# A change to a kernel

A Trainium2 kernel in raw Bass. Each change is traced through the code before it is run; then its result is given, and at the end why.

## The inputs

From the reference program:

~~~python
kernel_name = 'mk_gnn_ffn_d1_gnn_r32_0107b0'
~~~

The reference program's inputs, by name, type and shape:

~~~text
x: float32 [625, 256]
src: int32 [20000]
dst: int32 [20000]
L0_gnn_W0: float32 [512, 256]
L0_gnn_b0: float32 [256]
L0_gnn_W1: float32 [512, 256]
L0_gnn_b1: float32 [256]
L0_gnn_W2: float32 [512, 256]
L0_gnn_b2: float32 [256]
L0_gnn_Wf: float32 [1024, 256]
L0_gnn_bf: float32 [256]
L0_ffn_Wg: float32 [256, 8]
L0_ffn_bg: float32 [8]
L0_ffn_W1: float32 [8, 256, 512]
L0_ffn_b1: float32 [8, 512]
L0_ffn_W2: float32 [8, 512, 256]
L0_ffn_b2: float32 [8, 256]
~~~

## The kernel

This version passes the check below. Parts that the changes do not touch are left out, as marked.

~~~python
import concourse.bass as bass
from concourse import mybir
from contextlib import ExitStack
import numpy as np
NODES = 625
EDGES = 20000
D = 256
LEVELS = 3
EXPERTS = 8
HID = 512
EPS = 1e-5
P = 128
NT = -(-NODES // P)
NPAD = NT * P
LAST = NODES - (NT - 1) * P
KC = D // P
HC = HID // P
EP = 125
ET = EDGES // EP
EH = 2
# ... lines 21 to 27 left out
PANES = 4
# ... lines 29 to 38 left out
def chunks_before(u):
    return chunks_of(u)[0][0] if u < UNITS else CHUNKS
def turn_of_chunk(k):
    return 0 if k < UNROLL else 1 + (k - UNROLL) // (2 * UNROLL)
WD = 36
GRING = 2
# ... lines 45 to 51 stand in the diff
WARM_DEGREE, WARM_NORM, WARM_GATE, WARM_ROUTE, WARM_GATHER = 10, 12, 4, 10, 24
MAX_TILES = (2 * NODES + EXPERTS * (P - 1)) // P
MAX_PAIRS = MAX_TILES // 2
SLOT_TILES = 2 * (MAX_PAIRS + 2)
SPARE = NODES
FIXED = -(-2 * NODES // P)
AHEAD = 5
assert FIXED % 4 == 2 and SPARE + P <= NPAD + P
def build(nc, x, src, dst, W, B, Wf, bf, Wg, bg, W1, b1, W2, b2, out):
# ... lines 61 to 64 left out
    AX = mybir.AxisListType
    ds = bass.ds
    ctx = ExitStack()
    with ctx:
        def sb(name, shape, dt, scope=ctx):
            return scope.enter_context(nc.sbuf_tensor(name, shape, dt))
        def sem(name):
            return ctx.enter_context(nc.semaphore(name))
# ... lines 73 to 76 left out
        x_sb = sb("x_sb", [P, NT, D], f32)
        x1_sb = sb("x1_sb", [P, NT, D], f32)
        ident = sb("ident", [P, P], f32)
        ones_sq = sb("ones_sq", [P, P], f32r)
        ones_bf = sb("ones_bf", [P, P], bf16)
# ... lines 82 to 90 left out
        x2_rows = nc.dram_tensor("x2_rows", (NPAD + P, D), f32, kind="Internal").ap()
        count_lo = sb("count_lo", [P, P], i16)
        count_key = sb("count_key", [P, NT, max(TURN_W)], i16)
        gnn = ExitStack()
# ... lines 95 to 115 stand in the diff
        ys_lo = sb("ys_lo", [P, NT, D], f32r, gnn)
        xn = x1_sb
# ... lines 118 to 197 left out
        bank = [ctx.enter_context(nc.psum_tensor(f"bank{i}", [P, 512], f32)) for i in range(2)]
        cnt_ps = ctx.enter_context(nc.psum_tensor("cnt_ps", [P, 1024], f32))
        bank += [cnt_ps[:, 0:512], cnt_ps[:, 512:1024]]
        bank += [ctx.enter_context(nc.psum_tensor("bank4", [P, 512], f32))]
        g_ps = [ctx.enter_context(nc.psum_tensor(f"g_ps{i}", [P, 512], f32)) for i in range(3)]
        def g_tile(t):
            return g_ps[t // 2][:, (t % 2) * D:(t % 2) * D + D]
# ... lines 205 to 212 left out
        consts = sem("consts")
# ... lines 214 to 217 left out
        b_ready = sem("b_ready")
        ffn_consts = sem("ffn_consts")
        vec = sem("vec")
# ... lines 221 to 251 left out
        rstd_rough = sem("rstd_rough")
        newton_done = sem("newton_done")
# ... lines 254 to 261 stand in the diff
        meta_ready = sem("meta_ready")
        a_added = sem("a_added")
# ... lines 264 to 271 stand in the diff
        ys_hi_done = sem("ys_hi_done")
        ys_ready = sem("ys_ready")
        z_done = sem("z_done")
        g_done = sem("g_done")
        x1_ready = sem("x1_ready")
# ... lines 277 to 290 left out
        x_got = [sem(f"x_got{b}") for b in range(FIXED + 2)]
        x_t_done = sem("x_t_done")
        scattered = sem("scattered")
# ... lines 294 to 300 left out
        y_ready = sem("y_ready")
        experts_ready = sem("experts_ready")
# ... lines 303 to 316 stand in the diff
        def xn_bank(i):
            (a, b) = HALVES[Z_OUT[i][0]]
# ... lines 319 to 329 stand in the diff
        def pairs(eng):
            return eng.value_load(pairs_i[0:1, 0:1], min_val=0, max_val=MAX_PAIRS - FIXED // 2)
        def odd_tile(eng):
            return eng.value_load(pairs_i[0:1, 1:2], min_val=0, max_val=1)
        def first_experts(kind):
            _, ids = nc.values_load_multi_w_load_instructions(
# ... lines 336 to 370 left out
        def _(sp):
            def load_weights(l):
                if l < LEVELS:
                    sp.dma_start(w_stage[:, 0:2, :, :],
                                 W[l].rearrange("(h k p) d -> p h k d", h=2, k=KC)).then_inc(w_in[l], 16)
                sp.dma_start(w_stage[:, 2, :, :],
                             Wf[l * D:(l + 1) * D, :].rearrange("(k p) d -> p k d", k=KC)).then_inc(w_in[l], 16)
            sp.dma_start(dst_nat[:], dst.rearrange("(q j e) -> q j e", j=EH, e=EP)).then_inc(dst_in, 16)
            sp.dma_start(src_nat[:], src.rearrange("(q j e) -> q j e", j=EH, e=EP)).then_inc(src_in, 16)
            sp.wait_ge(x_zeroed, 1)
            sp.dma_start(x_sb[:, 0:NT - 1, :], x_rows).then_inc(x_in, 16)
            sp.dma_start(x_sb[0:LAST, NT - 1, :], x[(NT - 1) * P:NODES, :]).then_inc(x_in, 16)
            load_weights(0)
            sp.wait_ge(b_zeroed, 1)
# ... lines 385 to 390 stand in the diff
                sp.dma_start(w1_sb[:, e, :, :], W1[e].rearrange("(k p) h -> p k h", k=KC)).then_inc(ffn_w_in, 16)
                sp.dma_start(w2_sb[:, e, :, :], W2[e].rearrange("(k p) d -> p k d", k=HC)).then_inc(ffn_w_in, 16)
            for l in range(1, LEVELS + 1):
                sp.wait_ge(w_split, l)
                load_weights(l)
            sp.wait_ge(x1_ready, NT)
            sp.dma_start(out[0:(NT - 1) * P, :].rearrange("(t p) d -> p t d", p=P), x1_sb[:, 0:NT - 1, :])\
                .then_inc(x1_stored, 16)
            sp.dma_start(out[(NT - 1) * P:NODES, :], x1_sb[0:LAST, NT - 1, :]).then_inc(x1_stored, 16)
            sp.dma_start(out[SPARE:, :], x1_sb[:, 0, :]).then_inc(x1_stored, 16)
            for e in range(EXPERTS):
# ... lines 402 to 408 stand in the diff
            def chain(ins):
                n[0] += 1
                ins.then_inc(pool_chain, 1)
                pool.wait_ge(pool_chain, n[0])
            pool.memset(x_sb[:, NT - 1, :], 0.0).then_inc(x_zeroed, 1)
            chain(pool.memset(ident[:], 0.0))
            pool.affine_select(out=ident[:], in_=ident[:], compare_op=ALU.not_equal, fill=1.0, base=0,
                               pattern=[[-1, P]], channel_multiplier=1).then_inc(consts, 1)
# ... lines 417 to 426 left out
            last.then_inc(consts, 1)
            pool.memset(ones_bf[:], 1.0).then_inc(consts, 1)
            pool.iota(steps[:], pattern=[[WD, MAX_PASSES]], base=0, channel_multiplier=0,
                      allow_small_or_imprecise_dtypes=True).then_inc(consts, 1)
            pool.memset(a_f[:], 0.0).then_inc(a_zeroed, 1)
            chain(pool.memset(tri_bf[:], 0.0))
# ... lines 433 to 441 stand in the diff
            chain(pool.tensor_tensor(newton[:], newton[:], var_eps[:], ALU.mult))
            chain(pool.tensor_scalar(newton[:], newton[:], -0.5, 1.5, ALU.mult, ALU.add))
            chain(pool.tensor_tensor(rstd[:], rstd[:], newton[:], ALU.mult))
            chain(pool.tensor_tensor(shift[:], mv[:, :, 0], rstd[:], ALU.mult))
# ... lines 446 to 463 stand in the diff
                    parts = [(0, w_stage[:, 1, :, :]), (1, w_stage[:, 0, :, :]), (2, w_stage[:, 2, :, :])]
                for i, part in parts:
                    pool.tensor_copy(w_hi[:, r, :, i * D:(i + 1) * D], part).then_inc(pool_chain, 1)
# ... lines 467 to 478 left out
            lo, hi = span_bc[0:1, 0, :], span_bc[0:1, 1, :]
# ... lines 480 to 527 left out
            more = pairs(pool)
            is_odd = odd_tile(pool)
# ... lines 530 to 538 left out
            with pool.Fori(0, more) as p:
                for h in range(2):
# ... lines 541 to 545 left out
                    pool.wait_ge(get_taken, p * 2 + (h + 1))
                    pool.sem_inc(pool_turn, 1)
# ... lines 548 to 558 stand in the diff
            act.activation(std[:], ident[:, 0:NT], ACT.Sqrt)
            act.activation(a_hi[:, 2:, :], ident[:, 0:1].unsqueeze(2).broadcast_to((P, NT - 2, AW)), ACT.Copy,
                           scale=0.0).then_inc(a_zeroed, 1)
# ... lines 562 to 565 left out
            act.wait_ge(consts, 2)
            act.copy(iota_lo[:], count_lo[:].unsqueeze(2).broadcast_to((P, P, CT))).then_inc(tables, 1)
# ... lines 568 to 576 left out
            def chunk_starts(a):
                _, starts = nc.values_load_multi_w_load_instructions(
                    base_i[0:1, a:a + 8], engines=(mybir.EngineType.Activation,), min_val=0, max_val=NODES - 1,
                    skip_runtime_bounds_check_because="the least of a chunk's node numbers, which are below NODES")
                return starts
            def write_pair(g, a, starts):
                for k in (a, a + 1):
                    act.wait_ge(pane_done, k + 1)
                    if k >= 2:
                        act.wait_ge(a_written, k - 1)
                    act.copy((a_hi, a_f)[k % 2][:, :, ds(starts[k - a], TURN_W[g])],
                             pane(k).rearrange("p (n w) -> p n w", n=NT)).then_inc(a_written, 1)
            def write_chunks(g, a, b):
                for a in range(a, b, 8):
                    starts = chunk_starts(a)
                    for k in range(a, a + 8, 2):
                        write_pair(g, k, starts[k - a:k - a + 2])
# ... lines 594 to 602 left out
            def w_upper(i):
                act.copy(w_hi[:, 0, :, i * D:(i + 1) * D], w_stage[:, (1, 0, 2)[i], :, :]).then_inc(w_hi_done, 1)
            def ht_upper(i):
                (h, c) = Z_OUT[i]
# ... lines 607 to 620 stand in the diff
            xn_row(0)
            starts = chunk_starts(16)
            for j in range(4):
                write_pair(1, 16 + 2 * j, starts[2 * j:2 * j + 2])
# ... lines 625 to 628 left out
            for j in range(4):
                write_pair(2, 24 + 2 * j, starts[2 * j:2 * j + 2])
                if j < 3:
                    w_upper(j)
            key_table(4)
            starts = chunk_starts(32)
# ... lines 635 to 653 stand in the diff
                    act.wait_ge(gen_written, turn * UNROLL + (c + 2))
                    act.wait_ge(gen_done, turn * UNROLL + (c + 1))
                    act.copy(a_f[:, :, ds(start, WD)], gen_pane(c)).then_inc(gen_written, 1)
            act.wait_ge(meta_ready, 1)
            with act.If(general(act) > 0):
                act.sem_inc(gen_written, 2)
                act.wait_ge(gen_ready, 1)
                with act.Fori(0, pass_count(act)) as v:
                    act.wait_ge(gen_base, v + 1)
                    act.sem_inc(pass_begun, 1)
                    with act.Fori(0, TURNS) as g:
# ... lines 665 to 694 stand in the diff
                act.wait_ge(xc_t_ps, i + 1)
                act.copy(xc_t[:, :, i * P:(i + 1) * P],
                         bank[i % 2][:, 0:D].rearrange("p (k s) -> p k s", k=KC)).then_inc(xc_t_ready, 1)
            act.wait_ge(newton_done, 1)
            for t in range(NT):
                act.activation(x2_hi[:, t, :], xc[:, t, :], ACT.Copy, scale=rstd[:, t:t + 1]).then_inc(x2_hi_done, 1)
            for t in range(NT):
                act.activation(x2_f[:, t, :], xc[:, t, :], ACT.Copy, scale=rstd[:, t:t + 1]).then_inc(x2_f_done, 1)
# ... lines 703 to 726 left out
            more = pairs(act)
# ... lines 728 to 736 left out
        def _(dve):
            n = [0]
            def mark(ins):
                n[0] += 1
                ins.then_inc(vec, 1)
            def wait_marked():
                dve.wait_ge(vec, n[0])
            def chain(ins):
                mark(ins)
                wait_marked()
# ... lines 747 to 769 left out
            def relative_keys(t0, c0, c1):
# ... lines 771 to 774 left out
                lo = span_bc[0:EP, 0, c0:c1].unsqueeze(2).unsqueeze(3).broadcast_to((EP, c1 - c0, n_i // EH, EH))
# ... lines 776 to 832 left out
            for i in range(3):
                dve.wait_ge(w_hi_done, i + 1)
                last = dve.tensor_tensor(w_lo[:, 0, :, i * D:(i + 1) * D], w_stage[:, (1, 0, 2)[i], :, :],
                                         w_hi[:, 0, :, i * D:(i + 1) * D].bitcast(f32), ALU.subtract)
# ... lines 837 to 839 left out
            hot_pair(12)
# ... lines 841 to 860 stand in the diff
                dve.wait_ge(a_written, ready)
                for u in range(NT):
                    dve.tensor_tensor(a_hi[:, u, COLS[h]], a_hi[:, u, COLS[h]].bitcast(f32), a_f[:, u, COLS[h]],
                                      ALU.add).then_inc(a_added, 1)
            hot_pair(13)
            hot_pair(14)
            hot_pair(15)
# ... lines 868 to 882 stand in the diff
                                  gen_span[0:EP, 0, :].unsqueeze(2).broadcast_to((EP, UNITS, CT)), ALU.subtract)
# ... lines 884 to 899 left out
            with dve.If(general(dve) > 0):
# ... lines 901 to 919 left out
                with dve.Fori(0, pass_count(dve)) as v:
                    dve.wait_ge(gen_written, v * UNITS + 2)
                    dve.sem_inc(pass_begun, 1)
                    gen_windows()
                    dve.wait_ge(gen_base, v + 1)
                    dve.sem_inc(pass_begun, 1)
                    with dve.Fori(0, TURNS) as g:
                        gen_hot_turn(v * TURNS + g, g)
                    dve.tensor_scalar(gen_span[:, 0, :], gen_span[:, 0, :], float(WD), float(NPAD),
                                      ALU.add, ALU.min).then_inc(gen_moved, 1)
                    dve.wait_ge(gen_moved, v + 1)
# ... lines 931 to 990 stand in the diff
                last = dve.bn_aggr(mv[:, t, :], stats[:, t, :])
            chain(last)
            dve.tensor_scalar(var_eps[:], mv[:, :, 1], EPS, None, ALU.add).then_inc(var_ready, 1)
            for t in range(NT):
                dve.tensor_scalar(xc[:, t, :], x1_sb[:, t, :], mv[:, t, 0:1], None, ALU.subtract).then_inc(xc_ready, 1)
# ... lines 996 to 1106 left out
            more = pairs(dve)
# ... lines 1108 to 1121 left out
        def _(pe):
            def exact3(out_, lhs, rhs, first, last):
                (lh, ll), (rh, rl) = lhs, rhs
                pe.matmul(out_, lh, rh, start=first, stop=False, skip_group_check=True)
                pe.matmul(out_, lh, rl, start=False, stop=False, skip_group_check=True)
                return pe.matmul(out_, ll, rh, start=False, stop=last, skip_group_check=True)
# ... lines 1128 to 1130 left out
            pe.wait_ge(consts, 4)
            pe.wait_ge(span_ready, 1)
            pe.matmul(span_cols(0), ones_sq[0:EQ, :].bitcast(f32), span_diag[:, 0, :], start=True, stop=True)\
                .then_inc(span_ps, 1)
            pe.wait_ge(edge_nat_done, 2)
            for a in (1, 0):
# ... lines 1137 to 1156 stand in the diff
                    pe.wait_ge(hot_made, u + 2)
                for k, i0, n_i in chunks_of(u):
                    if k >= PANES:
                        pe.wait_ge(a_written, k - PANES + 1)
                    for i in range(i0, i0 + n_i):
                        last = pe.matmul(pane(k), hot_lo[:, u % RING, :, i], hot_keys(u)[:, 0, :, i],
                                         start=i == i0, stop=i == i0 + n_i - 1, skip_group_check=True)
                    last.then_inc(pane_done, 1)
# ... lines 1165 to 1181 left out
            for i, (h, c) in enumerate(Z_OUT):
                a, b = HALVES[h]
                for t in range(a // P, b // P):
# ... lines 1185 to 1209 stand in the diff
                    pe.wait_ge(gen_written, turn * UNROLL + (c + 1))
                    if c % GRING == 0:
                        pe.wait_ge(gen_hot, turn * UNROLL + (c + GRING))
                    for i in range(CT):
                        last = pe.matmul(bank[c % 2][:, 0:NT * WD], hot_lo[:, c % GRING, :, i],
# ... lines 1215 to 1217 left out
                    pe.matmul(gen_pane(c), ident[:], a_f[:, :, ds(start, WD)], start=False, stop=True,
                              skip_group_check=True).then_inc(gen_done, 1)
# ... lines 1220 to 1232 left out
            def degrees(ones, a_t):
                for u in range(NT):
                    pe.wait_ge(a_added, NT + u + 1)
                    for cols in parts:
                        last = pe.matmul(cnt_ps[:, cols], ones, a_t[:, u, cols], start=u == 0, stop=u == NT - 1,
                                         skip_group_check=True)
                last.then_inc(cnt_done, 1)
            with pe.If(is_general > 0):
                degrees(ones_sq[:].bitcast(f32), a_f)
# ... lines 1242 to 1334 stand in the diff
                pe.wait_ge(xc_ready, t + 1)
                if t >= 2:
                    pe.wait_ge(xc_t_ready, t - 1)
                for k in range(KC):
                    last = pe.transpose(bank[t % 2][:, k * P:(k + 1) * P], xc[:, t, k * P:(k + 1) * P], ident[:])
# ... lines 1340 to 1342 left out
            for t in range(NT):
                pe.wait_ge(xc_t_ready, t + 1)
                o = bank[4][:, t * EXPERTS:(t + 1) * EXPERTS]
                for k in range(KC):
                    last = pe.matmul(o, xc_t[:, k, t * P:(t + 1) * P], wg_sb[:, k, :], start=k == 0, stop=k == KC - 1,
                                     skip_group_check=True)
# ... lines 1349 to 1352 left out
            pe.matmul(before, tri_bf[:], both_bf[:].rearrange("p t e -> p (t e)"), start=True, stop=False,
                      skip_group_check=True)
# ... lines 1355 to 1357 left out
            for t in range(NT):
                last = pe.matmul(total, ones_bf[:], both_bf[:, t, :], start=False, stop=t == NT - 1,
                                 skip_group_check=True)
# ... lines 1361 to 1415 left out
            more = pairs(pe)
# ... lines 1417 to 1449 left out
~~~

## The check

Each version is built for the chip and then run in the instruction-level simulator with its race detector on. The run must end, and the outputs must be finite and agree with the reference within bounds. A version can fail by a data race, a semaphore race, a deadlock, NaN or inf, wrong values, a read of memory that it has not written, or a refusal by the build. The simulator fills memory that was never written with NaN and refuses most reads of bytes that still belong to an earlier tile.

## Change 1, to the kernel above

~~~diff
--- before.py
+++ after.py
@@ -45,7 +45,6 @@
 AW = NPAD + WD
 MAX_PASSES = -(-NODES // WD)
 LOW = 32
-BR = LOW + LEVELS + 1
 KEY = 1024
 assert 2 * CT * EP < 4096
 assert GRING * NT * WD * CT <= RING * KSLOT
@@ -95,21 +94,22 @@
         w_stage = sb("w_stage", [P, 3, KC, D], f32, gnn)
         w_hi = sb("w_hi", [P, 2, KC, 3 * D], f32r, gnn)
         w_lo = sb("w_lo", [P, 2, KC, 3 * D], f32r, gnn)
-        b_rows = sb("b_rows", [BR, D], f32, gnn)
-        b_split = sb("b_split", [BR, D], f32r, gnn)
-        row_pick = sb("row_pick", [BR, LEVELS + 1, P], f32r, gnn)
+        b_rows = sb("b_rows", [P, D], f32, gnn)
+        b_split = sb("b_split", [P, D], f32r, gnn)
+        row_pick = sb("row_pick", [P, P], f32r, gnn)
+        row_mask = sb("row_mask", [P, LEVELS + 1], f32, gnn)
+        b0_col = sb("b0_col", [P, KC], f32, gnn)
         a_f = sb("a_f", [P, NT, AW], f32, gnn)
         a_hi = sb("a_hi", [P, NT, AW], f32r, gnn)
-        rdeg = sb("rdeg", [P, NPAD], f32, gnn)
         cnt_f = sb("cnt_f", [P, NPAD], f32, gnn)
-        cnt_r = sb("cnt_r", [BR, NPAD], f32r, gnn)
+        cnt_r = sb("cnt_r", [P, NPAD], f32r, gnn)
         diag = sb("diag", [P, NT, P], f32, gnn)
         deg_col = sb("deg_col", [P, NT], f32, gnn)
         rdeg_col = sb("rdeg_col", [P, NT], f32, gnn)
-        b_level = sb("b_level", [BR, LEVELS, D], f32r, gnn)
+        b_level = sb("b_level", [P, LEVELS - 1, D], f32r, gnn)
         ut_hi = sb("ut_hi", [P, KC, NPAD], f32r, gnn)
         ut_lo = sb("ut_lo", [P, KC, NPAD], f32r, gnn)
-        ht_f = sb("ht_f", [P, KC, NPAD], f32, gnn)
+        z0 = sb("z0", [P, KC, NPAD], f32, gnn)
         ht_hi = sb("ht_hi", [P, KC, NPAD], f32r, gnn)
         ht_lo = sb("ht_lo", [P, KC, NPAD], f32r, gnn)
         ys_hi = sb("ys_hi", [P, NT, D], f32r, gnn)
@@ -254,8 +254,11 @@
         xn_ready = sem("xn_ready")
         xn_t_done = sem("xn_t_done")
         ht_hi_done = sem("ht_hi_done")
-        ht_f_done = sem("ht_f_done")
-        h0_copied = sem("h0_copied")
+        own0_ps = sem("own0_ps")
+        own0_ready = sem("own0_ready")
+        own0_scaled = sem("own0_scaled")
+        z0_ready = sem("z0_ready")
+        x_added = sem("x_added")
         g_added = sem("g_added")
         ht_ready = sem("ht_ready")
         a_written = sem("a_written")
@@ -264,8 +267,7 @@
         cnt_done = sem("cnt_done")
         cnt_read = sem("cnt_read")
         rdeg_ready = sem("rdeg_ready")
-        rdeg_ps = sem("rdeg_ps")
-        u0_ready = sem("u0_ready")
+        b0_in = sem("b0_in")
         ut_hi_done = sem("ut_hi_done")
         ut_ready = sem("ut_ready")
         ys_done = sem("ys_done")
@@ -303,14 +305,13 @@
         row_pairs_ready = sem("row_pairs_ready")
         row_ps = sem("row_ps")
         rows_ready = sem("rows_ready")
-        all_scattered = sem("all_scattered")
         pool_turn = sem("pool_turn")
         x1_stored = sem("x1_stored")
+        all_scattered = sem("all_scattered")
         block = ctx.enter_context(nc.Block())
         x_rows = x[0:(NT - 1) * P, :].rearrange("(t p) d -> p t d", p=P)
         HALVES = [(0, 3 * P), (3 * P, NPAD)]
         Z_OUT = [(h, c) for h in range(2) for c in range(KC)]
-        Z_ORDER = (2, 3, 0, 1)
         def part(i):
             (h, c) = Z_OUT[i]
             return slice(*HALVES[h]), c
@@ -319,11 +320,11 @@
             return (bank[2], bank[3], bank[4], g_ps[0])[i][:, 0:b - a]
         def z_bank(i):
             return bank[i][:, 0:HALVES[Z_OUT[i][0]][1] - HALVES[Z_OUT[i][0]][0]]
-        def rdeg_bank(h):
-            return (bank[4][:, 0:HALVES[0][1]], g_ps[2][:, D:2 * D])[h]
-        YS_ORDER = (3, 4, 0, 1, 2)
-        def ys_bank(l, j):
-            return bank[(4, 2, 3)[j % 3] if l == 0 else (4, 0, 1)[j % 3]][:, 0:D]
+        def own0_bank(i):
+            (a, b) = HALVES[Z_OUT[i][0]]
+            return (g_ps[0], bank[4])[i % 2][:, 0:b - a]
+        def ys_bank(l, t):
+            return bank[(4, 2, 3, 2, 3)[t] if l == 0 else (4, 2, 3)[t % 3]][:, 0:D]
         COLS = [slice(0, SPLIT), slice(SPLIT, NPAD)]
         def gather_ps():
             return bank[0].rearrange("p (k s) -> p k s", k=KC)
@@ -385,6 +386,8 @@
             for i, b in enumerate(B + [bf]):
                 for row in (i, LOW + i):
                     sp.dma_start(b_rows[row:row + 1, :], b.unsqueeze(0)).then_inc(small_in, 16)
+            sp.dma_start(b0_col[:], B[0].rearrange("(k p) -> p k", k=KC), allow_slow_non_contiguous=True)\
+                .then_inc(b0_in, 16)
             sp.dma_start(wg_sb[:], Wg.rearrange("(k p) e -> p k e", k=KC)).then_inc(ffn_w_in, 16)
             sp.dma_start(bg_bc[:], bg.partition_broadcast(P)).then_inc(ffn_w_in, 16)
             for e in range(EXPERTS):
@@ -402,7 +405,13 @@
                 sp.dma_start(b1_bc[:, e, :], b1[e].partition_broadcast(P)).then_inc(ffn_b_in, 16)
             sp.dma_start(b2_bc[:], b2.rearrange("e d -> (e d)").partition_broadcast(P)
                          .rearrange("p (e d) -> p e d", e=EXPERTS)).then_inc(ffn_b_in, 16)
-            sp.wait_ge(all_scattered, 1)
+            sp.wait_ge(experts_ready, 2)
+            more = pairs(sp)
+            is_odd = odd_tile(sp)
+            for h in range(2):
+                sp.wait_ge(x_got[h], more * 16 + 16)
+            sp.wait_ge(scattered, more * 32 + is_odd * 16 + FIXED * 16)
+            sp.sem_inc(all_scattered, 1)
         @block.gpsimd
         def _(pool):
             n = [0]
@@ -433,9 +442,8 @@
             pool.affine_select(out=tri_bf[:], in_=tri_bf[:], compare_op=ALU.is_ge, fill=1.0, base=0,
                                pattern=[[-1, P]], channel_multiplier=1).then_inc(consts, 1)
             pool.wait_ge(consts, 1)
-            pool.tensor_tensor(row_pick[:], ident[0:BR, 0:LEVELS + 1].unsqueeze(2).broadcast_to((BR, LEVELS + 1, P)),
-                               ident[0:BR, LOW:LOW + LEVELS + 1].unsqueeze(2).broadcast_to((BR, LEVELS + 1, P)),
-                               ALU.add).then_inc(b_ready, 1)
+            chain(pool.tensor_tensor(row_mask[:], ident[:, 0:LEVELS + 1], ident[:, LOW:LOW + LEVELS + 1], ALU.add))
+            pool.tensor_copy(row_pick[:], row_mask[:, LEVELS:].broadcast_to((P, P))).then_inc(b_ready, 1)
             pool.wait_ge(var_ready, 1)
             pool.wait_ge(rstd_rough, 1)
             chain(pool.tensor_tensor(newton[:], rstd[:], rstd[:], ALU.mult))
@@ -446,18 +454,18 @@
             pool.tensor_scalar(shift[:], shift[:], -1.0, None, ALU.mult).then_inc(rstd_ready, 1)
             pool.wait_ge(small_in, 16 * 2 * (LEVELS + 1))
             chain(pool.tensor_copy(b_split[:], b_rows[:]))
-            pool.tensor_tensor(b_split[LOW:, :], b_rows[LOW:, :], b_split[LOW:, :].bitcast(f32), ALU.subtract)\
-                .then_inc(b_ready, 1)
+            pool.tensor_tensor(b_split[LOW:2 * LOW, :], b_rows[LOW:2 * LOW, :], b_split[LOW:2 * LOW, :].bitcast(f32),
+                               ALU.subtract).then_inc(b_ready, 1)
             pool.wait_ge(b_ready, 2)
-            for l in range(LEVELS):
-                pool.tensor_tensor(b_level[:, l, :], b_split[:].bitcast(f32),
-                                   row_pick[:, l, 0:1].bitcast(f32).broadcast_to((BR, D)), ALU.mult).then_inc(b_ready, 1)
-                pool.wait_ge(b_ready, 3 + l)
+            for l in range(1, LEVELS):
+                pool.tensor_tensor(b_level[:, l - 1, :], b_split[:].bitcast(f32),
+                                   row_mask[:, l:l + 1].broadcast_to((P, D)), ALU.mult).then_inc(b_ready, 1)
             def split_weights(l):
                 r = l % 2
                 pool.wait_ge(w_in[l], 32 if l < LEVELS else 16)
                 if l >= 2:
-                    pool.wait_ge(z_done if l - 2 < LEVELS else g_done, 4 * (l - 1))
+                    pool.wait_ge(z_done, 4 * (l - 1))
+                    pool.wait_ge(g_added, l - 1)
                 parts = [(2, w_stage[:, 2, :, :])]
                 if l < LEVELS:
                     chain(pool.tensor_tensor(w_stage[:, 0, :, :], w_stage[:, 0, :, :], w_stage[:, 1, :, :], ALU.subtract))
@@ -548,11 +556,6 @@
                     gather(h, row_get[:, h:h + 1])
             with pool.If(is_odd > 0):
                 late_scatter(more * 2 + FIXED, 0, more * 2 + 1)
-                pool.wait_ge(scattered, more * 32 + (FIXED + 1) * 16)
-            pool.wait_ge(scattered, more * 32 + FIXED * 16)
-            for h in range(2):
-                pool.wait_ge(x_got[h], more * 16 + 16)
-            pool.sem_inc(all_scattered, 1)
         @block.scalar
         def _(act):
             act.wait_ge(consts, 1)
@@ -607,14 +610,17 @@
                 act.wait_ge(xn_t_done, i + 1)
                 a, b = HALVES[h]
                 act.copy(ht_hi[:, c, a:b], xn_bank(i)).then_inc(ht_hi_done, 1)
-                act.copy(ht_f[:, c, a:b], xn_bank(i)).then_inc(h0_copied, 1)
-            def ys_upper(l, j):
-                t = j if l == 0 else YS_ORDER[j]
-                act.wait_ge(ys_done, l * NT + j + 1)
+            def own0_out(i):
+                cols, c = part(i)
+                act.wait_ge(own0_ps, i + 1)
+                act.activation(z0[:, c, cols], own0_bank(i), ACT.Identity, bias=b0_col[:, c:c + 1])\
+                    .then_inc(own0_ready, 1)
+            def ys_upper(l, t):
+                act.wait_ge(ys_done, l * NT + t + 1)
                 if l == 0:
-                    act.copy(ys_hi[:, t, :], ys_bank(l, j)).then_inc(ys_hi_done, 1)
+                    act.copy(ys_hi[:, t, :], ys_bank(l, t)).then_inc(ys_hi_done, 1)
                 else:
-                    act.activation(ys_hi[:, t, :], ys_bank(l, j), ACT.Copy, scale=rdeg_col[:, t:t + 1])\
+                    act.activation(ys_hi[:, t, :], ys_bank(l, t), ACT.Copy, scale=rdeg_col[:, t:t + 1])\
                         .then_inc(ys_hi_done, 1)
             write_chunks(1, 8, 16)
             act.wait_ge(rstd_ready, 1)
@@ -635,19 +641,32 @@
             for j in range(4):
                 write_pair(2, 32 + 2 * j, starts[2 * j:2 * j + 2])
                 ht_upper(j)
-            write_chunks(3, 40, 48)
+            def write_units(g, u):
+                starts = chunk_starts(chunks_before(u))
+                for j in range(2):
+                    write_pair(g, chunks_before(u) + 2 * j, starts[2 * j:2 * j + 2])
+                return starts[4:]
+            def write_rest(g, u, starts):
+                for j in range(2):
+                    write_pair(g, chunks_before(u) + 2 * j, starts[2 * j:2 * j + 2])
+            rest = write_units(3, 24)
+            write_rest(3, 26, rest)
             ys_upper(0, 0)
-            write_chunks(3, 48, 56)
+            rest = write_units(3, 28)
+            act.wait_ge(b0_in, 16)
             ys_upper(0, 1)
-            starts = chunk_starts(56)
-            for j in range(2):
-                write_pair(4, 56 + 2 * j, starts[2 * j:2 * j + 2])
+            own0_out(0)
+            write_rest(3, 30, rest)
             ys_upper(0, 2)
-            for j in range(2, 4):
-                write_pair(4, 56 + 2 * j, starts[2 * j:2 * j + 2])
+            rest = write_units(4, 32)
+            own0_out(1)
             ys_upper(0, 3)
-            write_chunks(4, 64, 72)
+            write_rest(4, 34, rest)
+            own0_out(2)
+            rest = write_units(4, 36)
             ys_upper(0, 4)
+            write_rest(4, 38, rest)
+            own0_out(3)
             def gen_write_turn(turn, g):
                 for c in range(UNROLL):
                     start = gen_start(act, g * UNROLL + c)
@@ -665,30 +684,19 @@
                         gen_write_turn(v * TURNS + g, g)
                 act.drain().then_inc(gen_complete, 1)
             act.wait_ge(cnt_read, 1)
-            act.copy(cnt_r[:], cnt_f[0:BR, :]).then_inc(cnt_read, 1)
-            for i in Z_ORDER:
-                cols, c = part(i)
-                act.wait_ge(u0_ready, c + 1)
-                act.copy(ut_hi[:, c, cols], ht_f[:, c, cols]).then_inc(ut_hi_done, 1)
+            act.copy(cnt_r[:], cnt_f[:]).then_inc(cnt_read, 1)
             for l in range(LEVELS):
-                for j, i in enumerate(Z_ORDER):
+                for i in range(4):
                     cols, c = part(i)
-                    if l == LEVELS - 1:
-                        continue
-                    act.wait_ge(z_done, 4 * l + j + 1)
-                    act.activation(ut_hi[:, c, cols], z_bank(i), ACT.Relu).then_inc(ut_hi_done, 1)
+                    if l == 0:
+                        act.wait_ge(z0_ready, i + 1)
+                    else:
+                        act.wait_ge(z_done, 4 * l + i + 1)
+                    act.activation(ut_hi[:, c, cols], z0[:, c, cols] if l == 0 else z_bank(i), ACT.Relu)\
+                        .then_inc(ut_hi_done, 1)
                 if l < LEVELS - 1:
-                    for j in range(NT):
-                        ys_upper(l + 1, j)
-                to = ht_hi if l < LEVELS - 1 else ut_hi
-                if l < LEVELS - 1:
-                    act.wait_ge(g_added, l + 1)
-                else:
-                    act.wait_ge(z_done, 4 * l + 2)
-                for j, i in enumerate(Z_ORDER):
-                    cols, c = part(i)
-                    act.wait_ge(ht_f_done, 4 * l + j + 1)
-                    act.copy(to[:, c, cols], ht_f[:, c, cols]).then_inc(ht_hi_done, 1)
+                    for t in range(NT):
+                        ys_upper(l + 1, t)
             act.wait_ge(var_ready, 2)
             act.activation(std[:], var_eps[:], ACT.Sqrt).then_inc(std_ready, 1)
             for i in range(NT):
@@ -841,20 +849,18 @@
             for i in range(4):
                 (a, b), c = HALVES[Z_OUT[i][0]], Z_OUT[i][1]
                 dve.wait_ge(ht_hi_done, i + 1)
-                dve.wait_ge(h0_copied, i + 1)
                 dve.tensor_tensor(ht_lo[:, c, a:b], xn_bank(i), ht_hi[:, c, a:b].bitcast(f32),
                                   ALU.subtract).then_inc(ht_ready, 1)
             dve.wait_ge(flagged, 1)
             chain(dve.tensor_reduce(meta[:], flags[:], AX.X, ALU.max))
             dve.tensor_scalar(meta_i[:], meta[:], 0.0, None, ALU.is_ge).then_inc(meta_ready, 1)
-            def ys_lower(l, j):
-                t = j if l == 0 else YS_ORDER[j]
-                dve.wait_ge(ys_hi_done, l * NT + j + 1)
+            def ys_lower(l, t):
+                dve.wait_ge(ys_hi_done, l * NT + t + 1)
                 if l == 0:
-                    dve.tensor_tensor(ys_lo[:, t, :], ys_bank(l, j), ys_hi[:, t, :].bitcast(f32),
+                    dve.tensor_tensor(ys_lo[:, t, :], ys_bank(l, t), ys_hi[:, t, :].bitcast(f32),
                                       ALU.subtract).then_inc(ys_ready, 1)
                 else:
-                    dve.scalar_tensor_tensor(ys_lo[:, t, :], ys_bank(l, j), rdeg_col[:, t:t + 1],
+                    dve.scalar_tensor_tensor(ys_lo[:, t, :], ys_bank(l, t), rdeg_col[:, t:t + 1],
                                              ys_hi[:, t, :].bitcast(f32), ALU.mult, ALU.subtract)\
                         .then_inc(ys_ready, 1)
             def add_halves(h, ready):
@@ -868,15 +874,15 @@
             ys_lower(0, 0)
             dve.wait_ge(tables, 6)
             hot_pair(16)
+            ys_lower(0, 1)
             hot_pair(17)
-            ys_lower(0, 1)
+            ys_lower(0, 2)
             add_halves(0, SPLIT_CHUNK)
-            ys_lower(0, 2)
             hot_pair(18)
+            ys_lower(0, 3)
             hot_pair(19)
-            ys_lower(0, 3)
+            ys_lower(0, 4)
             add_halves(1, CHUNKS)
-            ys_lower(0, 4)
             def gen_windows():
                 dve.tensor_tensor(edge_rel[:, 1, :].rearrange("p (c i) -> p c i", i=CT),
                                   edge_key[:].rearrange("p (c i) -> p c i", i=CT),
@@ -931,60 +937,55 @@
             dve.wait_ge(cnt_done, 1)
             dve.tensor_copy(cnt_f[:], cnt_ps[:, 0:NPAD]).then_inc(cnt_read, 1)
             dve.wait_ge(cnt_read, 1)
-            dve.wait_ge(h0_copied, 4)
-            for c in range(KC):
-                dve.tensor_tensor(ht_f[:, c, :], ht_f[:, c, :], cnt_f[:], ALU.mult).then_inc(u0_ready, 1)
-            for j, i in enumerate(Z_ORDER):
+            def scale_own0(i):
                 cols, c = part(i)
-                dve.wait_ge(ut_hi_done, j + 1)
-                dve.tensor_tensor(ut_lo[:, c, cols], ht_f[:, c, cols], ut_hi[:, c, cols].bitcast(f32),
-                                  ALU.subtract).then_inc(ut_ready, 1)
-            chain(dve.tensor_tensor(diag[:], cnt_f[:].rearrange("p (t m) -> p t m", t=NT),
-                                    ident[:].unsqueeze(1).broadcast_to((P, NT, P)), ALU.mult))
-            chain(dve.tensor_reduce(deg_col[:], diag[:], AX.X, ALU.add))
+                dve.wait_ge(own0_ready, i + 1)
+                dve.tensor_tensor(z0[:, c, cols], z0[:, c, cols], cnt_f[:, cols], ALU.mult).then_inc(own0_scaled, 1)
+            def add_gathered(i):
+                cols, c = part(i)
+                dve.wait_ge(own0_scaled, i + 1)
+                dve.wait_ge(z_done, i + 1)
+                dve.tensor_tensor(z0[:, c, cols], z0[:, c, cols], z_bank(i), ALU.add).then_inc(z0_ready, 1)
+            def ut_lower(l, i):
+                cols, c = part(i)
+                dve.wait_ge(ut_hi_done, 4 * l + i + 1)
+                dve.scalar_tensor_tensor(ut_lo[:, c, cols], z0[:, c, cols] if l == 0 else z_bank(i), 0.0,
+                                         ut_hi[:, c, cols].bitcast(f32), ALU.max, ALU.subtract).then_inc(ut_ready, 1)
+            for i in range(4):
+                scale_own0(i)
+            add_gathered(0)
+            mark(dve.tensor_tensor(diag[:], cnt_f[:].rearrange("p (t m) -> p t m", t=NT),
+                                   ident[:].unsqueeze(1).broadcast_to((P, NT, P)), ALU.mult))
+            add_gathered(1)
+            ut_lower(0, 0)
+            ut_lower(0, 1)
+            add_gathered(2)
+            wait_marked()
+            mark(dve.tensor_reduce(deg_col[:], diag[:], AX.X, ALU.add))
+            add_gathered(3)
+            ut_lower(0, 2)
+            ut_lower(0, 3)
+            wait_marked()
             chain(dve.tensor_scalar(deg_col[:], deg_col[:], 1.0, None, ALU.max))
             dve.reciprocal(rdeg_col[:], deg_col[:]).then_inc(rdeg_ready, 1)
             dve.wait_ge(rdeg_ready, 1)
-            dve.tensor_tensor(diag[:], rdeg_col[:].unsqueeze(2).broadcast_to((P, NT, P)),
-                              ident[:].unsqueeze(1).broadcast_to((P, NT, P)), ALU.mult).then_inc(rdeg_ready, 1)
-            for l in range(LEVELS):
-                if l == 0:
-                    dve.wait_ge(ut_ready, 4)
-                else:
-                    dve.wait_ge(ht_ready, 4 * (l + 1))
-                for j, i in enumerate(Z_ORDER):
-                    cols, c = part(i)
-                    if l < LEVELS - 1:
-                        dve.wait_ge(ut_hi_done, 4 * (l + 1) + j + 1)
-                        dve.scalar_tensor_tensor(ut_lo[:, c, cols], z_bank(i), 0.0, ut_hi[:, c, cols].bitcast(f32),
-                                                 ALU.max, ALU.subtract).then_inc(ut_ready, 1)
-                    else:
-                        dve.wait_ge(z_done, 4 * l + j + 1)
-                    if l == 0 and j == 0:
-                        dve.wait_ge(rdeg_ps, 1)
-                        dve.tensor_copy(rdeg[:, 0:HALVES[0][1]], rdeg_bank(0)).then_inc(rdeg_ready, 1)
-                        dve.tensor_copy(rdeg[:, HALVES[0][1]:], rdeg_bank(1)).then_inc(rdeg_ready, 1)
-                        dve.wait_ge(rdeg_ready, 4)
-                    dve.scalar_tensor_tensor(ht_f[:, c, cols], z_bank(i), 0.0, rdeg[:, cols],
-                                             ALU.max, ALU.mult).then_inc(ht_f_done, 1)
-                if l < LEVELS - 1:
-                    for j in range(NT):
-                        ys_lower(l + 1, j)
-                for j, i in enumerate(Z_ORDER):
-                    cols, c = part(i)
-                    dve.wait_ge(ht_hi_done, 4 * (l + 1) + j + 1)
-                    hi, lo = (ht_hi, ht_lo) if l < LEVELS - 1 else (ut_hi, ut_lo)
-                    dve.tensor_tensor(lo[:, c, cols], ht_f[:, c, cols], hi[:, c, cols].bitcast(f32),
-                                      ALU.subtract).then_inc(ht_ready, 1)
-            G_ORDER = (4, 0, 1, 2, 3)
-            for t in G_ORDER:
+            dve.wait_ge(g_added, 1)
+            for t in range(NT):
+                dve.tensor_tensor(x1_sb[:, t, :], g_tile(t), x_sb[:, t, :], ALU.add).then_inc(x_added, 1)
+            for l in range(1, LEVELS):
+                for t in range(NT):
+                    ys_lower(l, t)
+                for i in range(4):
+                    ut_lower(l, i)
+            dve.wait_ge(x_added, NT)
+            for t in range(NT):
                 same_bank = [u for u in range(NT) if u // 2 == t // 2]
-                dve.wait_ge(g_done, max(YS_ORDER.index(u) + 1 for u in same_bank))
-                dve.tensor_tensor(x1_sb[:, t, :], g_tile(t), x_sb[:, t, :], ALU.add).then_inc(x1_ready, 1)
-                n_x1 = G_ORDER.index(t) + 1
-                if n_x1 in (1, 3, NT):
-                    dve.wait_ge(x1_ready, n_x1)
-                    for u in G_ORDER[max(n_x1 - 2, 0):n_x1]:
+                dve.wait_ge(g_done, same_bank[-1] + 1)
+                dve.scalar_tensor_tensor(x1_sb[:, t, :], g_tile(t), rdeg_col[:, t:t + 1], x1_sb[:, t, :],
+                                         ALU.mult, ALU.add).then_inc(x1_ready, 1)
+                if t == same_bank[-1]:
+                    dve.wait_ge(x1_ready, t + 1)
+                    for u in same_bank:
                         last = dve.bn_stats(stats[:, u, :], x1_sb[:, u, :])
             chain(last)
             for t in range(NT):
@@ -1137,20 +1138,26 @@
                 for j in range(EH):
                     last = pe.transpose(bank[3 + a][0:EP, j * EQ:(j + 1) * EQ], edge_nat[:, a, j, :], ident[0:EQ, 0:EQ])
             last.then_inc(edge_t_done, 1)
-            def ys_product(l, j):
-                t = j if l == 0 else YS_ORDER[j]
-                r, cols, o = l % 2, slice(t * P, (t + 1) * P), ys_bank(l, j)
+            def ys_product(l, t):
+                r, cols, o = l % 2, slice(t * P, (t + 1) * P), ys_bank(l, t)
                 (hi, lo) = (ht_hi, ht_lo) if l == 0 else (ut_hi, ut_lo)
                 for k in range(KC):
                     last = exact3(o, (hi[:, k, cols], lo[:, k, cols]),
                                   (w_hi[:, r, k, 0:D], w_lo[:, r, k, 0:D]), k == 0, k == KC - 1)
                 last.then_inc(ys_done, 1)
-            def g_product(l, t, hi=ht_hi, lo=ht_lo):
+            def own0_product(i):
+                cols, c = part(i)
+                m = slice(D + c * P, D + (c + 1) * P)
+                for k in range(KC):
+                    last = exact3(own0_bank(i), (w_hi[:, 0, k, m], w_lo[:, 0, k, m]),
+                                  (ht_hi[:, k, cols], ht_lo[:, k, cols]), k == 0, k == KC - 1)
+                last.then_inc(own0_ps, 1)
+            def g_product(l, t, hi, lo, first=False):
                 r, cols = l % 2, slice(t * P, (t + 1) * P)
                 for k in range(KC):
                     last = exact3(g_tile(t), (hi[:, k, cols], lo[:, k, cols]),
-                                  (w_hi[:, r, k, 2 * D:], w_lo[:, r, k, 2 * D:]), False,
-                                  l == LEVELS and k == KC - 1)
+                                  (w_hi[:, r, k, 2 * D:], w_lo[:, r, k, 2 * D:]), first and t % 2 == 0 and k == 0,
+                                  l in (0, LEVELS) and k == KC - 1)
                 return last
             def sum_unit(u):
                 if u % 2 == 0:
@@ -1185,25 +1192,33 @@
                     pe.wait_ge(xn_ready, t + 1)
                     last = pe.transpose(xn_bank(i)[:, t * P - a:(t + 1) * P - a], xn[:, t, c * P:(c + 1) * P], ident[:])
                 last.then_inc(xn_t_done, 1)
-            for u in range(20, 28):
+            def sum_pair(u):
                 sum_unit(u)
+                sum_unit(u + 1)
+            for u in range(20, 28, 2):
+                sum_pair(u)
             pe.wait_ge(w_split, 1)
             pe.wait_ge(ht_ready, 4)
             ys_product(0, 0)
-            for u in range(28, 32):
-                sum_unit(u)
+            sum_pair(28)
             ys_product(0, 1)
-            for u in range(32, 34):
-                sum_unit(u)
+            own0_product(0)
+            sum_pair(30)
             ys_product(0, 2)
-            for u in range(34, 36):
-                sum_unit(u)
+            sum_pair(32)
             pe.wait_ge(ys_ready, 1)
+            own0_product(1)
+            pe.wait_ge(ys_ready, 2)
             ys_product(0, 3)
-            for u in range(36, 40):
-                sum_unit(u)
-            pe.wait_ge(ys_ready, 2)
+            sum_pair(34)
+            pe.wait_ge(own0_ready, 1)
+            own0_product(2)
+            sum_pair(36)
+            pe.wait_ge(ys_ready, 3)
             ys_product(0, 4)
+            sum_pair(38)
+            pe.wait_ge(own0_ready, 2)
+            own0_product(3)
             def gen_sum_turn(turn, g):
                 for c in range(UNROLL):
                     start = gen_start(pe, g * UNROLL + c)
@@ -1242,93 +1257,72 @@
             with pe.Else():
                 degrees(ones_sq[:], a_hi)
             pe.wait_ge(a_written, CHUNKS)
-            pe.wait_ge(b_ready, 2 + LEVELS)
-            for t in range(NT):
-                pe.matmul(g_tile(t), row_pick[:, LEVELS, :], b_split[:], start=t % 2 == 0, stop=False,
-                          skip_group_check=True)
-            for t in range(NT):
-                last = g_product(0, t)
-            last.then_inc(g_added, 1)
-            def gathered_sum(l, i, y_parts, a_t, first, last):
+            def gathered_sum(i, y_parts, a_t, first):
                 cols, c = part(i)
                 m = slice(c * P, (c + 1) * P)
                 for u in range(NT):
                     for y in y_parts:
                         step = pe.matmul(z_bank(i), y[:, u, m], a_t[:, u, cols],
                                          start=first and u == 0 and y is y_parts[0],
-                                         stop=last and u == NT - 1 and y is y_parts[-1], skip_group_check=True)
-                if last:
-                    step.then_inc(z_done, 1)
-            def own_part(l, i, bias, cnt, first, last):
+                                         stop=u == NT - 1 and y is y_parts[-1], skip_group_check=True)
+                step.then_inc(z_done, 1)
+            def own_part(l, i, bias, cnt):
                 cols, c = part(i)
                 m = slice(c * P, (c + 1) * P)
-                pe.matmul(z_bank(i), bias[:, l, m], cnt[:, cols], start=first, stop=False, skip_group_check=True)
+                pe.matmul(z_bank(i), bias[:, l - 1, m], cnt[:, cols], start=True, stop=False, skip_group_check=True)
                 for k in range(KC):
-                    step = exact3(z_bank(i), (w_hi[:, l % 2, k, D + c * P:D + (c + 1) * P],
-                                              w_lo[:, l % 2, k, D + c * P:D + (c + 1) * P]),
-                                  (ut_hi[:, k, cols], ut_lo[:, k, cols]), False, last and k == KC - 1)
-                if last and c == KC - 1:
-                    step.then_inc(z_done, KC)
+                    exact3(z_bank(i), (w_hi[:, l % 2, k, D + c * P:D + (c + 1) * P],
+                                       w_lo[:, l % 2, k, D + c * P:D + (c + 1) * P]),
+                           (ut_hi[:, k, cols], ut_lo[:, k, cols]), False, False)
             def add_h(l):
-                pe.wait_ge(ht_ready, 4 * (l + 1))
                 for t in range(NT):
-                    step = g_product(l, t)
+                    step = g_product(l, t, ut_hi, ut_lo, l == 1)
                 step.then_inc(g_added, 1)
             def level_sums(l, y_parts, a_t, bias, cnt):
                 if l == 0:
-                    pe.wait_ge(ys_ready, NT)
                     for i in range(4):
                         if i == 2:
-                            pe.wait_ge(cnt_read, 2)
-                        gathered_sum(l, i, y_parts, a_t, True, False)
-                    pe.wait_ge(ut_ready, 4)
-                    for i in Z_ORDER[:2]:
-                        own_part(l, i, bias, cnt, False, True)
-                    pe.wait_ge(rdeg_ready, 2)
-                    flat = diag[:].rearrange("p t m -> p (t m)")
-                    pe.matmul(rdeg_bank(0), ones_sq[:].bitcast(f32), flat[:, slice(*HALVES[0])], start=True, stop=True,
-                              skip_group_check=True)
-                    pe.matmul(rdeg_bank(1), ones_sq[:].bitcast(f32), flat[:, slice(*HALVES[1])], start=False, stop=True,
-                              skip_group_check=True).then_inc(rdeg_ps, 1)
-                    for i in Z_ORDER[2:]:
-                        own_part(l, i, bias, cnt, False, True)
+                            pe.wait_ge(cnt_read, 1)
+                        gathered_sum(i, y_parts, a_t, True)
                 else:
-                    pe.wait_ge(ut_ready, 4 * l + 2)
-                    pe.wait_ge(ht_f_done, 4 * (l - 1) + 2)
-                    own_part(l, 2, bias, cnt, True, False)
-                    own_part(l, 3, bias, cnt, True, False)
-                    pe.wait_ge(rdeg_ready, 4)
-                    for j in range(NT):
-                        if j == 1:
-                            pe.wait_ge(ht_f_done, 4 * l)
-                        if j == YS_ORDER.index(0):
-                            pe.wait_ge(ut_ready, 4 * l + 4)
-                        if j >= 3:
-                            pe.wait_ge(ys_ready, l * NT + j - 2)
-                        ys_product(l, j)
+                    pe.wait_ge(ut_ready, 4 * (l - 1) + 2)
+                    own_part(l, 0, bias, cnt)
+                    own_part(l, 1, bias, cnt)
+                    for t in range(NT):
+                        if t == 1:
+                            pe.wait_ge(ut_ready, 4 * l)
+                        if t >= 3:
+                            pe.wait_ge(ys_ready, l * NT + t - 2)
+                        ys_product(l, t)
                     pe.wait_ge(ys_ready, l * NT + 3)
-                    own_part(l, 1, bias, cnt, True, False)
+                    own_part(l, 3, bias, cnt)
+                    pe.wait_ge(x_added, NT)
+                    add_h(l)
                     pe.wait_ge(ys_ready, (l + 1) * NT)
-                    own_part(l, 0, bias, cnt, True, False)
-                    for i in (2, 3):
-                        gathered_sum(l, i, y_parts, a_t, False, True)
-                    if l < LEVELS - 1:
-                        add_h(l)
-                    for i in (0, 1):
-                        gathered_sum(l, i, y_parts, a_t, False, True)
+                    own_part(l, 2, bias, cnt)
+                    for i in range(4):
+                        gathered_sum(i, y_parts, a_t, False)
             for l in range(LEVELS):
                 if l:
                     pe.wait_ge(w_split, l + 1)
+                if l == 1:
+                    pe.wait_ge(cnt_read, 2)
                 with pe.If(is_general > 0):
-                    level_sums(l, [ys_hi[:].bitcast(f32), ys_lo[:].bitcast(f32)], a_f, b_level[:].bitcast(f32),
-                               cnt_f[0:BR, :])
+                    level_sums(l, [ys_hi[:].bitcast(f32), ys_lo[:].bitcast(f32)], a_f, b_level[:].bitcast(f32), cnt_f)
                 with pe.Else():
                     level_sums(l, [ys_hi, ys_lo], a_hi, b_level, cnt_r)
-            add_h(LEVELS - 1)
+                if l == 0:
+                    pe.wait_ge(b_ready, 2 + (LEVELS - 1))
+                    pe.wait_ge(own0_ready, 4)
+                    for t in range(NT):
+                        pe.matmul(g_tile(t), row_pick[:], b_split[:], start=t % 2 == 0, stop=False, skip_group_check=True)
+                    for t in range(NT):
+                        last = g_product(0, t, ht_hi, ht_lo)
+                    last.then_inc(g_added, 1)
             pe.wait_ge(w_split, LEVELS + 1)
-            for j, t in enumerate(YS_ORDER):
-                if j in (0, 2):
-                    pe.wait_ge(ht_ready, 4 * LEVELS + (4 if j else 2))
+            for t in range(NT):
+                if t in (0, 3):
+                    pe.wait_ge(ut_ready, 4 * LEVELS - (0 if t else 2))
                 g_product(LEVELS, t, ut_hi, ut_lo).then_inc(g_done, 1)
             keep_busy(WARM_NORM)
             for t in range(NT):
~~~

### Trace

1. Hunks in diff order.
 - Constants: `BR` goes.
 - Buffers: `b_rows`, `b_split`, `cnt_r` grow to 128 partitions. `row_pick`, `b_level` shrink, `row_mask`, `b0_col` are new, `rdeg` goes, and `z0` replaces `ht_f`.
 - Semaphores: `own0_ps`, `own0_ready`, `own0_scaled`, `z0_ready`, `x_added`, `b0_in` are new. `ht_f_done`, `h0_copied`, `rdeg_ps`, `u0_ready` go.
 - Helpers: `own0_bank` uses g_ps[0] and bank[4]. `ys_bank` is renumbered, `rdeg_bank` removed.
 - SP: a DMA into `b0_col`; the final scatter waits move here from Pool.
 - Pool: row mask, bias split, `b_level`, new weight-slot waits.
 - ACT: `own0_out`, `ys_upper`, chunk order, level loop.
 - DVE: `ys_lower` order, own part, gather, degree, x1 sums.
 - PE: own0 products, level sums, the g chain.

2. Space. `rdeg` frees 2560 B a partition, `row_pick` 1536 and `b_level` 1024, while 24 B are added. Use falls.

3. Bias on Pool. `row_mask` adds two ident slices, so column l is 1 on rows l and 32+l, and `row_pick` repeats column 3. `b_ready` goes 1 (row_pick), 2 (split), 3 and 4 (levels 1 and 2). PE waits for `2 + (LEVELS - 1)` = 4, which matches. The zero fill of `b_rows` stands in left-out lines. `b_level[:, l - 1, m]` fits the two stored levels.

4. Is the order on banks safe during the own0 phase? xn_bank(3) is g_ps[0]; `pe.wait_ge(ht_ready, 4)` precedes own0_product(0). own0_product(1) takes bank 4 after `ys_ready` 1, which covers ys tile 0. ys tile 3 reuses bank 2 after `ys_ready` 2, and tile 4 bank 3 after 3. own0_product(2) and (3) wait for `own0_ready` 1 and 2. Each reuse has its reader's count.

5. Can the interleaving lock up? PE: tile 1, own0(0), units 30-31, tile 2, units 32-33, own0(1), tile 3, units 34-35, own0(2), units 36-37, tile 4, units 38-39, own0(3). ACT consumes in a matching order: tile 1, own0(0), rest of 30, tile 2, units 32, own0(1), tile 3, rest 34, own0(2), units 36, tile 4, rest 38, own0(3). DVE makes hot_pair(17) (units 34-35) after tile 1 only, and tile 2 follows without needing it. No cycle shows.

6. Level 0. `level_sums` no longer waits on `ys_ready` NT itself. In the earlier code `add_halves(1, CHUNKS)` came before tile 4's lower part, which read bank 2, and `degrees` overwrites bank 2; that needed a wait in the left-out lines just above it. On DVE, tile 4 now also comes ahead of `add_halves(1, CHUNKS)`, whose counts `degrees` awaits. Nothing printed contradicts the order. Banks 2 and 3 wait for `cnt_read` 1, the only PSUM reader of the counts.

7. `z0`: ACT writes it (`own0_ready`), DVE scales (`own0_scaled`), adds the z bank (`z_done` i+1, `z0_ready`), ACT relus (`ut_hi_done`), DVE subtracts. Every link has a wait. own_part(1, 0) and (1, 1) overwrite banks 0 and 1 after `ut_ready` 2, posted after both were read.

8. Removed waits around `rdeg_col`. The old PE code had `pe.wait_ge(rdeg_ready, 2)` in level 0 and `pe.wait_ge(rdeg_ready, 4)` before the level-1 ys products. Both are gone. Who now orders ACT's read in `act.activation(ys_hi[:, t, :], ys_bank(l, t), ACT.Copy, scale=rdeg_col[:, t:t + 1])`?
 - The writer is `dve.reciprocal(rdeg_col[:], deg_col[:]).then_inc(rdeg_ready, 1)`, issued after ut_lower(0, 3), a `wait_marked()` and a chained max.
 - `ys_upper(1, 0)` waits only `ys_done` 6. ACT's earlier waits reach `z0_ready` 4, posted by add_gathered(3), before the reciprocal.
 - PE before posting `ys_done` 6 waits `cnt_read` 2, `own0_ready` 4, `b_ready` 4, `w_split` 2, `ut_ready` 2. For tile 1 it adds `ut_ready` 4, posted by ut_lower(0, 3), still before the reciprocal.
 - The only surviving wait is `dve.wait_ge(rdeg_ready, 1)`, on DVE itself.

9. Could another path close it? `x_added` is posted after the reciprocal, but PE waits for it only in front of `add_h(l)`, after the five ys products. For tile 3, `ys_ready` 6 comes from ys_lower(1, 0), after DVE's own wait, so tiles 3 and 4 are ordered. Tiles 0, 1 and 2 are not. `w_split` 2 has left-out lines, but the printed DVE stretch from `add_gathered` to the reciprocal holds no weight work that could carry this order. A DVE increment for an earlier instruction says nothing about a later one. The Trainium skill's architecture page says the engines run in parallel and synchronise only through semaphores, so ACT's read and DVE's write of `rdeg_col` are unordered.

10. What would the value be? `rdeg_col` has no earlier printed writer, so a read that won would be a read of memory that was never written. In time, PE has two own parts, the level-0 g products and a ys product between, so the reciprocal probably lands first. The values would then likely be right and only the ordering is missing.

11. Remaining places.
 - g chain: level 0 stops, DVE adds it to x_sb, and `x_added` NT precedes the level-1 start in the same banks. The start is only on even tiles, and odd tiles find cleared bits.
 - Final products wait `ut_ready` 10, then 12, against a total of 12.
 - Weight slots: `z_done` 4(l-1) and `g_added` l-1 cover both readers of the slot.
 - Level 1 ys banks 4, 2, 3, 4, 2: own_part 3 waits for tile 2, own_part 2 for all.
 - SP's last waits use the former totals, 32 per pair, 16 for an odd tile, FIXED*16.
 - `b0_in` 16 precedes the first own0_out.

12. Weighing. The one fault found is the unwaited `rdeg_col` read by ACT for tiles 0 to 2 of level 1. It is unordered on every schedule, so a race detector should report it even where timing gives the right numbers. A read of memory that it has not written is a less likely alternative on an unlucky schedule. The forecast is a data race.

Verdict before the run: it fails with a data race (chance of passing: 11 in 100).

### Result

The version failed with a data race.

~~~text
RaceCondition: Single-core race (core 0)
READ(rdeg_col) without proper synchronization with prior op WRITE(rdeg_col) which is DVE instruction #109, but this READ is only synchronized with DVE instructions through #105.
Prior Instruction I-1895 : DVE Reciprocal wait:S[vec]>=9 out=[dt.float32@rdeg_col_set:[[5, 128], [1, 5]]] in=[dt.float32@deg_col_set:[[5, 128], [1, 5]]]  update:S[rdeg_ready]++1
Current Instruction I-1419 : ACT Activation wait:S[ys_done]>=6 out=[dt.float32r@ys_hi_set:[[1280, 128], [1, 256]]] in=[dt.float32@bank4_set:[[512, 128], [1, 256]], 0, dt.float32@rdeg_col_set:[[5, 128], [1, 1]], 0] func=ActivationFunctionType.Copy  update:S[ys_hi_done]++1
~~~

## Trying a fix

Step 8 found this: I-1895, DVE #109, is the `reciprocal` writing `rdeg_col`; I-1419 is ACT's `ys_upper(1, 0)`, whose `ys_done` 6 reaches DVE only through #105. ACT itself must wait for `rdeg_ready` 1, ahead of every scaled `ys_upper`.

~~~diff
--- before.py
+++ after.py
@@ -696,4 +696,5 @@
                         .then_inc(ut_hi_done, 1)
                 if l < LEVELS - 1:
+                    act.wait_ge(rdeg_ready, 1)
                     for t in range(NT):
                         ys_upper(l + 1, t)
~~~

The new wait orders tiles 0 to 4 of both later levels after the `reciprocal`. `rdeg_ready` now gets one increment, so 1 is the full count. No cycle arises: before it DVE needs ACT only through `ut_hi_done` 4, posted ahead of the new wait. At level 1 the repeated wait is already met. The main risk is a hidden fault, such as SP's `experts_ready` 2, which rests on left-out lines. Chance of passing: 86 in 100.

The patched version passed the check.

The run confirms the cause and found no fault behind it; the patched version was not run on a chip. The wait cures the fault and gives up no overlap that was safe; its repeat at level 1 is redundant. A PE wait before the level-1 products would also do, but it orders products that do not read `rdeg_col`; so "ACT itself must wait" is too strict. The forecast's "only through `ut_hi_done` 4" is false: DVE also has `dve.wait_ge(own0_ready, i + 1)`, likewise posted earlier by ACT. The forecast also credits `ys_done` 6 with reaching #105. Counted back from the `reciprocal` at #109, #105 is `add_gathered(3)`, which ACT reaches by its own wait for `z0_ready` 4; PE's `ut_ready` 2 reaches only `ut_lower(0, 1)`. Its SP risk was a guess at left-out lines.

## Why change 1 failed

The deciding rule is from the Trainium skill's architecture page: engines run in parallel and synchronise only through semaphores. Before the change, `pe.wait_ge(rdeg_ready, 2)` in level 0, and again `pe.wait_ge(rdeg_ready, 4)` ahead of the level-1 `ys_product` loop, made each later `ys_done` imply the reciprocal; both went with the `rdeg` broadcast. A chip is exposed too, since ACT could scale by old bytes; whether timing would hide it is not run.

The trace in hindsight. Step 8 decided it and holds: the counts it lists stop short of the reciprocal. Step 9 rightly left tiles 0 to 2 open and closed tile 3. The message names tile 0 and settles the doubt over `w_split` 2, whose lines are left out: it carries no order as far as the reciprocal. Step 6 rested on left-out lines for its earlier wait; the pass of the patched version bears out the new order under the check, but does not show what those lines hold. The guess in step 10 that the reciprocal "probably lands first" agrees with the message, which lists the reciprocal as the prior instruction; its timing on a chip is not run.

To carry over. When a change removes a consumer and the waits that served it, list every other reader of what those waits covered: a wait on PE can be the only order between a DVE write and an ACT read.
